# A change to a kernel

A Trainium2 kernel in raw Bass. Each change is traced through the code before it is run; then its result is given, and at the end why.

## The inputs

The reference program's inputs, by name, type and shape:

~~~text
L0_attn_x: float32 [2, 1024, 128]
L0_attn_W_q: float32 [128, 128]
L0_attn_W_k: float32 [128, 128]
L0_attn_W_v: float32 [128, 128]
L0_attn_W_o: float32 [128, 128]
L0_ffn_ln_gamma: float32 [128]
L0_ffn_ln_beta: float32 [128]
L0_ffn_fc1_q: int32 [128, 512]
L0_ffn_fc1_scales: float32 [1, 512]
L0_ffn_fc1_bias: float32 [512]
L0_ffn_fc2_q: int32 [512, 128]
L0_ffn_fc2_scales: float32 [4, 128]
L0_ffn_fc2_bias: float32 [128]
L1_attn_ln_gamma: float32 [128]
L1_attn_ln_beta: float32 [128]
L1_attn_Wq: float32 [128, 128]
L1_attn_bq: float32 [128]
L1_attn_Wk: float32 [128, 128]
L1_attn_bk: float32 [128]
L1_attn_Wv: float32 [128, 128]
L1_attn_bv: float32 [128]
L1_attn_Wo: float32 [128, 128]
L1_attn_bo: float32 [128]
L1_attn_mu: float32 [1, 1, 1, 1]
L1_ffn_w_gate: int32 [384, 128]
L1_ffn_w_up: int32 [384, 128]
L1_ffn_w_down: int32 [128, 384]
L2_attn_norm1_g: float32 [128]
L2_attn_norm1_b: float32 [128]
L2_attn_qkv_w: float32 [384, 128]
L2_attn_proj_w: float32 [128, 128]
L2_attn_proj_b: float32 [128]
L2_attn_norm2_g: float32 [128]
L2_attn_norm2_b: float32 [128]
L2_attn_fc1_w: float32 [512, 128]
L2_attn_fc1_b: float32 [512]
L2_attn_fc2_w: float32 [128, 512]
L2_attn_fc2_b: float32 [128]
L2_ffn_gate_w: float32 [16, 128]
L2_ffn_gate_bias: float32 [16]
L2_ffn_gate_proj: float32 [16, 176, 128]
L2_ffn_up_proj: float32 [16, 176, 128]
L2_ffn_down_proj: float32 [16, 128, 176]
L2_ffn_shared_gate_w: float32 [352, 128]
L2_ffn_shared_up_w: float32 [352, 128]
L2_ffn_shared_down_w: float32 [128, 352]
L3_attn_Wq: float32 [128, 128]
L3_attn_bq: float32 [128]
L3_attn_Wk: float32 [128, 128]
L3_attn_bk: float32 [128]
L3_attn_Wv: float32 [128, 128]
L3_attn_bv: float32 [128]
L3_attn_Wo: float32 [128, 128]
L3_attn_bo: float32 [128]
L3_ffn_Wr: float32 [128, 8]
L3_ffn_br: float32 [8]
L3_ffn_W1: float32 [8, 128, 512]
L3_ffn_b1: float32 [8, 512]
L3_ffn_W2: float32 [8, 512, 128]
L3_ffn_b2: float32 [8, 128]
~~~

## The kernel

This version passes the check below. Parts that the changes do not touch are left out, as marked.

~~~python
import concourse.bass as bass
from concourse import mybir
from contextlib import ExitStack
F32 = mybir.dt.float32
BF16 = mybir.dt.bfloat16
I32 = mybir.dt.int32
ALU = mybir.AluOpType
ACT = mybir.ActivationFunctionType
AX = mybir.AxisListType
P = 128
D = 128
B = 2
S = 1024
TOK = B * S
NT = TOK // P
CH = 512
NC = TOK // CH
TPC = CH // P
H = 16
HD = D // H
HG = 4
NG = B * H // HG
KT = S // P
QH = S // CH
VC = 16
TERMS = 6
ROWS = TERMS * HD
SHIFT = 3
Q_PART = (0, 0, 0, 1, 1, 2)
K_PART = (0, 1, 2, 0, 1, 0)
BF16_BIG = 0xF180
BF16_ONE = 0x3F80
SCORE_SCALE = float(HD) ** -0.5
EPS = 1e-5
# ... lines 35 to 39 left out
COLS = dict(g0=0, b0=1, s1=2, fb1=6, g1=10, bb1=11, bq1=12, bk1=13, mu=14, g2a=15, b2a=16,
            g2b=17, b2b=18, fb2=19, bq3=23, bk3=24, eb1=25, eb2=57)
NCOLS = 65
RW = dict(fc2b=0, bv1=128, bo1=256, pb2=384, fc2b2=512, bkv3=640, bo3=896)
NROWS = 1024
WM = dict(q0=0, qs0=1, k0=2, ks0=3, v0=4, o0=5, q1=6, k1=7, v1=8, o1=9, q2=10, kv2=11, p2=13,
          q3=14, kv3=15, o3=17)
NW = 18
def sandwich(nc, x, w, cols, rows, rope, fc1q, fc2q, s2row, l1int, l2fc, r2w, r2b, moe2, moe2sel,
             r3w, r3b, moe3a, moe3b, consts, out, only=None):
    def on(n):
        return only is None or n == only
    ctx = ExitStack()
    with ctx:
        def sb(name, shape, dt=F32):
            return ctx.enter_context(nc.sbuf_tensor(name, shape, dt))
        def sem(name):
            return ctx.enter_context(nc.semaphore(name))
        X = sb("X", [P, TOK])
        XH = sb("XH", [P, TOK])
        XN = sb("XN", [P, TOK])
        hT = sb("hT", [P, TOK])
        ARENA = sb("ARENA", [P, 32768])
        QS = [sb(f"QS{i}", [P, 2, S], BF16) for i in range(2)]
        KZ = [sb("KZ0", [P, HG, S], BF16)[:, :, :], hT[:, :].bitcast(BF16).rearrange("p (h n) -> p h n", h=HG)]
        Vg = [sb(f"Vg{i}", [P, KT, HG, VC]) for i in range(2)]
        OS = sb("OS", [P, CH])
        NM = [sb(f"NM{i}", [P, HG * KT]) for i in range(2)]
        NR = sb("NR", [P, HG * KT])
        NB = [sb(f"NB{i}", [P, SHIFT, HG * KT], BF16) for i in range(2)]
        MT = sb("MT", [SHIFT * HG * KT, P], BF16)
        R4 = sb("R4", [P, TPC, HG])
        NMU = sb("NMU", [P, 1])
        W = sb("W", [P, NW, D])
        C = sb("C", [P, NCOLS])
        RWS = sb("RWS", [1, NROWS])
# ... lines 76 to 80 left out
        STY, STX = sb("STY", [P, NT * 6]), sb("STX", [P, NT * 6])
        MVY, MVX = sb("MVY", [P, NT, 2]), sb("MVX", [P, NT, 2])
        SDY, SDX, SDK = sb("SDY", [P, NT]), sb("SDX", [P, NT]), sb("SDK", [P, NT])
        RSY, RSX, RSK = sb("RSY", [P, NT]), sb("RSX", [P, NT]), sb("RSK", [P, NT])
        NBY, NBX = sb("NBY", [P, NT]), sb("NBX", [P, NT])
        ZERO = sb("ZERO", [P, 32])
        EPSC = sb("EPSC", [P, 3])
        PS = ctx.enter_context(nc.psum_tensor("PS", [P, 8 * CH], F32))
        def bank(i, a=0, b=CH):
            return PS[:, i * CH + a:i * CH + b]
        Yp = PS[:, 4 * CH:8 * CH]
        Vall = XH
        AT = XN
        def tile(buf, t):
            if isinstance(t, int):
                return buf[:, t * D:(t + 1) * D]
            return buf[:, bass.ds(t * D, D)]
        def chunk(buf, c):
            if isinstance(c, int):
                return buf[:, c * CH:(c + 1) * CH]
            return buf[:, bass.ds(c * CH, CH)]
        def col(name, n=0):
            return C[:, COLS[name] + n:COLS[name] + n + 1]
        def arena(at, n):
            return ARENA[:, at:at + n]
        PB = [arena(2048 * i, 2048).rearrange("p (h q) -> p h q", h=HG) for i in range(3)]
        COS = arena(6144, S)
        SIN = arena(6144 + S, S)
        PARTS = ARENA[:, 24576:24576 + 6144].bitcast(BF16).rearrange("p (m t n) -> p m t n", m=2, t=3)
        TA = arena(14336, CH)
        TB = arena(14336 + CH, CH)
        QF = [arena(30720, CH), arena(30720 + CH, CH)]
        qx = nc.dram_tensor("qx", (B * H, ROWS + SHIFT, S), BF16, kind="Internal").ap()
        kx = nc.dram_tensor("kx", (B * H, ROWS, S), BF16, kind="Internal").ap()
        mx = nc.dram_tensor("mx", (2, SHIFT * HG * KT, P), BF16, kind="Internal").ap()
# ... lines 116 to 135 left out
            def __init__(self, eng, s):
                self.eng, self.s, self.n = eng, s, 0
            def mark(self, ins):
                ins.then_inc(self.s, 1)
                self.n += 1
            def wait(self):
                self.eng.wait_ge(self.s, self.n)
            def link(self, ins):
                self.mark(ins)
                self.wait()
        class Edge:
            def __init__(self, y=None, y0=0, y_at=4, add=None, inner=False, turn=True, eps2=None,
                         keep=False, scale=1.0, bias=None):
                self.y, self.y0, self.y_at, self.add, self.inner = y, y0, y_at, add, inner
                self.turn, self.eps2, self.keep, self.scale, self.bias = turn, eps2, keep, scale, bias
                self.norm_y = y is not None and not inner
                self.n_y, self.n_x = n_edge
                n_edge[0] += NC * self.norm_y
                n_edge[1] += NC * turn
            def stream(self):
                return XH if self.inner else X
        def dve_stats(dve, own, st, mv, src, c):
            for t in range(c * TPC, c * TPC + TPC):
                ins = dve.bn_stats(st[:, t * 6:t * 6 + 6], src(t))
            own.link(ins)
            for t in range(c * TPC, c * TPC + TPC):
                ins = dve.bn_aggr(mv[:, t, :], st[:, t * 6:t * 6 + 6])
            return ins
        def dve_scales(dve, own, mv, sd, rs, nb, c):
            k = slice(c * TPC, c * TPC + TPC)
            own.link(dve.reciprocal(rs[:, k], sd[:, k]))
            return dve.scalar_tensor_tensor(out=nb[:, k], in0=mv[:, k, 0], scalar=-1.0, in1=rs[:, k],
                                            op0=ALU.mult, op1=ALU.mult)
        def dve_edge(dve, own, e):
            def y_stats(c):
                dve.wait_ge(e.y, e.y0 + c + 1)
                if e.add is not None:
                    own.link(dve.scalar_tensor_tensor(out=chunk(XH, c), in0=bank(e.y_at + c), scalar=e.add,
                                                      in1=chunk(XH, c), op0=ALU.mult, op1=ALU.add))
                src = (lambda t: tile(XH, t)) if e.add is not None else (lambda t: tile(Yp, t))
                dve_stats(dve, own, STY, MVY, src, c).then_inc(y_var, 1)
            def y_scales(c):
                dve.wait_ge(y_root, e.n_y + c + 1)
                dve_scales(dve, own, MVY, SDY, RSY, NBY, c).then_inc(y_scale, 1)
            def x_stats(c):
                if e.norm_y:
                    dve.wait_ge(y_norm, e.n_y + c + 1)
                    own.link(dve.tensor_tensor(chunk(X, c), chunk(X, c), chunk(XN, c), ALU.add))
                elif e.inner:
                    dve.wait_ge(e.y, e.y0 + c + 1)
                    own.link(dve.tensor_tensor(chunk(XH, c), chunk(XH, c), bank(e.y_at + c), ALU.add))
                else:
                    dve.wait_ge(x_in[c], 16)
                if e.turn:
                    dve_stats(dve, own, STX, MVX, lambda t: tile(e.stream(), t), c).then_inc(x_var, 1)
            def x_scales(c):
                dve.wait_ge(x_root, e.n_x + c + 1)
                dve_scales(dve, own, MVX, SDX, RSX, NBX, c).then_inc(x_scale, 1)
# ... lines 194 to 209 left out
            def root(sd, mv, c, bias, scale=1.0):
                k = slice(c * TPC, c * TPC + TPC)
                return act.activation(sd[:, k], mv[:, k, 1], ACT.Sqrt, bias=bias, scale=scale)
            def apply(src, rs, nb, c):
                for t in range(c * TPC, c * TPC + TPC):
                    ins = act.activation(tile(XN, t), tile(src, t), ACT.Identity, scale=rs[:, t:t + 1],
                                         bias=nb[:, t:t + 1])
                return ins
            def y_roots(c):
                act.wait_ge(y_var, e.n_y + c + 1)
                root(SDY, MVY, c, EPSC[:, 0:1]).then_inc(y_root, 1)
            def y_apply(c):
                act.wait_ge(y_scale, e.n_y + c + 1)
                apply(Yp if e.add is None else XH, RSY, NBY, c).then_inc(y_norm, 1)
            def x_roots(c):
                act.wait_ge(x_var, e.n_x + c + 1)
                if e.keep:
                    root(SDK, MVX, c, EPSC[:, 0:1])
                if e.eps2 is None:
                    ins = root(SDX, MVX, c, EPSC[:, 0:1])
                else:
                    ins = root(SDX, MVX, c, EPSC[:, e.eps2:e.eps2 + 1], 1.0 + EPS2[e.eps2])
                ins.then_inc(x_root, 1)
            def x_apply(c):
                act.wait_ge(x_scale, e.n_x + c + 1)
                apply(e.stream(), RSX, NBX, c).then_inc(xn_ready, 1)
            def turned(c):
                act.wait_ge(xt_ready, e.n_x + c + 1)
                if e.bias is None:
                    ins = act.activation(chunk(hT, c), bank(c), ACT.Copy)
                else:
                    ins = act.activation(chunk(hT, c), bank(c), ACT.Identity, scale=e.scale, bias=e.bias)
                ins.then_inc(h_ready, 1)
# ... lines 243 to 254 left out
        def pe_edge(pe, e):
            if e.turn:
                for c in range(NC):
                    pe.wait_ge(xn_ready, e.n_x + c + 1)
                    for t in range(c * TPC, c * TPC + TPC):
                        ins = pe.transpose(PS[:, t * D:(t + 1) * D], tile(XN, t), ident[:, :])
                    ins.then_inc(xt_ready, 1)
        A = {}
        BASE = 1
        def sems(L, names):
            for nm in names.split():
                A[L, nm] = sem(f"L{L}_{nm}")
        COMMON = "proj qf rope pads1 part0 res part1 part2 vt vall q_wr ld0 ld1 vg o_sb ot ot_free aT aTs "
        sems(0, COMMON + "a_mm a_red b_mm b_exp pv nm nmt mt m_wr m_ld0 m_ld1")
        sems(1, COMMON + "s_mm s_act mul pv")
        def group_rows(t, g, hh):
            v = t.rearrange("(g p x) r n -> g x r p n", p=2, x=2)
            if isinstance(g, int):
                return v[g, hh]
            return v[bass.ds(g, 1), hh].rearrange("g r p n -> (g r) p n")
        def gcols(buf, g, a, b):
            if isinstance(g, int):
                return buf[:, g * 256 + a:g * 256 + b]
            return buf[:, bass.ds(g * 256 + a, b - a)]
        def group_place(g, qh):
            v = AT[:, :].rearrange("p (b a i g e) -> p b a g i e", b=B, a=QH, i=TPC, g=HG)
            if isinstance(g, int):
                w = v[:, g // HG, qh, g % HG]
            else:
                w = v[:, bass.ds(g // HG, 1), qh, bass.ds(g % HG, 1)].rearrange("p b g i e -> p (b g i) e")
            return w.rearrange("p i (h d) -> p i h d", h=HG)
        def pe_values(pe, L, n_h, vbias):
            pe.wait_ge(h_ready, n_h)
            if vbias is not None:
                pe.wait_ge(cbase, NBASE)
            for t in range(NT):
                dst = PS[:, 4 * CH + t * D:4 * CH + (t + 1) * D]
                ins = pe.matmul(dst, tile(hT, t), W[:, WM[f"v{L}"], :], start=True, stop=vbias is None)
                if vbias is not None:
                    ins = pe.matmul(dst, ones1[:, :], RWS[:, vbias:vbias + D], start=False, stop=True)
                if t % TPC == TPC - 1:
                    ins.then_inc(A[L, "vt"], 1)
        def act_values(act, L):
            dst = Vall[:, :].rearrange("p (b g k e) -> p b g k e", b=B, g=HG, k=KT)
            for c in range(NC):
                act.wait_ge(A[L, "vt"], c + 1)
                k0 = (c % QH) * TPC
                act.activation(dst[:, c // QH, :, k0:k0 + TPC, :],
                               bank(4 + c).rearrange("p (k g e) -> p g k e", k=TPC, g=HG), ACT.Copy)\
                   .then_inc(A[L, "vall"], 1)
        def pool_group_values(pool, L, g, par):
            pool.tensor_copy(Vg[par][:, :, :, 0:HD],
                             gcols(Vall, g, 0, 256).rearrange("p (k h d) -> p k h d", k=KT, h=HG))\
                .then_inc(A[L, "vg"], 1)
        def pe_project(pe, L, mats):
            for c in range(NC):
                if c == 1:
                    pe.wait_ge(A[L, "vall"], NC)
                if c >= 2:
                    pe.wait_ge(A[L, "qf"], 2 * (c - 1))
                for m, name in enumerate(mats):
                    ins = pe.matmul(bank(4 * (c % 2) + m), W[:, WM[name], :], chunk(hT, c),
                                    start=True, stop=True)
                ins.then_inc(A[L, "proj"], 1)
# ... lines 319 to 332 left out
        def act_split_one(act, L, i):
            c, m = divmod(i, 2)
            dst = PARTS[:, m, :, c * CH:(c + 1) * CH]
            act.wait_ge(A[L, "qf"], i + 1)
            act.activation(dst[:, 0], QF[m], ACT.Copy).then_inc(A[L, "part0"], 1)
            act.wait_ge(A[L, "res"], i + 1)
            act.activation(dst[:, 1], QF[m], ACT.Copy).then_inc(A[L, "part1"], 1)
        def act_split(act, L):
            for i in range(2 * NC):
                act_split_one(act, L, i)
        def act_bias_split(act, L):
            for i in range(2 * NC):
                c, m = divmod(i, 2)
                act.wait_ge(A[L, "proj"], c + 1)
                if i >= 2:
                    act.wait_ge(A[L, "part2"], i - 1)
                act.activation(QF[m], bank(4 * (c % 2) + m), ACT.Identity,
                               bias=col(("bq1", "bk1")[m])).then_inc(A[L, "qf"], 1)
                act_split_one(act, L, i)
        def pool_split(pool, L):
            for i in range(2 * NC):
                c, m = divmod(i, 2)
                dst = PARTS[:, m, :, c * CH:(c + 1) * CH]
                pool.wait_ge(A[L, "part0"], i + 1)
                pool.tensor_tensor(QF[m], QF[m], dst[:, 0], ALU.subtract).then_inc(A[L, "res"], 1)
                pool.wait_ge(A[L, "res"], i + 1)
                pool.wait_ge(A[L, "part1"], i + 1)
                pool.tensor_tensor(dst[:, 2], QF[m], dst[:, 1], ALU.subtract)\
                    .then_inc(A[L, "part2"], 1)
        def sp_stack(sp, L, b):
            sp.wait_ge(A[L, "part2"], 2 * QH * (b + 1))
            for m, (dst, parts) in enumerate(((qx, Q_PART), (kx, K_PART))):
                for t, part in enumerate(parts):
                    sp.dma_start(dst[b * H:(b + 1) * H, t * HD:(t + 1) * HD, :],
                                 PARTS[:, m, part, b * S:(b + 1) * S]).then_inc(A[L, "q_wr"], 16)
            sp.wait_ge(A[L, "q_wr"], 16 * 2 * TERMS * (b + 1))
        def sp_stacks(sp, L):
            sp_stack(sp, L, 0)
            sp_load_group(sp, L, 0, 0)
            sp_stack(sp, L, 1)
            sp.wait_ge(A[L, "pads1"], 4)
        def sp_load_group(sp, L, g, par):
            for hh in range(2):
                keys = KZ[par].rearrange("r (p x) n -> r x p n", x=2)[:, hh]
                for dst, rows, src in ((QS[par], ROWS + SHIFT, qx), (keys, ROWS, kx)):
                    sp.dma_start(dst[64 * hh:64 * hh + rows, :, :], group_rows(src, g, hh))\
                      .then_inc(A[L, f"ld{par}"], 16)
        LD = 64
        def pool_key_pads(pool, keys, ready):
            keys = keys.rearrange("r (p x) n -> r x p n", x=2)
            for hh in range(2):
                other = 64 - 64 * hh
                pool.memset(keys[other:other + 64, hh], 0.0).then_inc(ready, 1)
                pool.wait_ge(ready, 2 * hh + 1)
                pool.memset(keys[64 * hh + 32:64 * hh + 64, hh], 1.0).then_inc(ready, 1)
                pool.wait_ge(ready, 2 * hh + 2)
        def act_out(act, L, g, qh, pv):
            act.wait_ge(A[L, "pv"], pv)
            act.wait_ge(A[L, "ot"], BASE + QH * g + qh)
            act.activation(OS[:, :], bank(6), ACT.Copy).then_inc(A[L, "o_sb"], 1)
        def pe_out(pe, L, g, qh):
            pe.wait_ge(A[L, "o_sb"], BASE + QH * g + qh + 1)
            pe.wait_ge(A[L, "ot_free"], BASE + QH * g + qh)
            for i in range(TPC):
                ins = pe.transpose(bank(7, i * P, i * P + P), OS[:, i * P:i * P + P], ident[:, :])
            ins.then_inc(A[L, "ot"], 1)
        def dve_out(dve, own, L, g, qh):
            dve.wait_ge(A[L, "ot"], BASE + QH * g + qh + 1)
            v = bank(7).rearrange("p (i h e) -> p i h e", i=TPC, h=HG)
            dve.reciprocal(R4[:, :, :], v[:, :, :, HD]).then_inc(A[L, "rope"], 1)
            rope0 = 2 * NC if L == 0 else 0
            dve.wait_ge(A[L, "rope"], rope0 + QH * g + qh + 1)
            dve.tensor_tensor(group_place(g, qh),
                              v[:, :, :, 0:HD], R4[:, :, :].unsqueeze(3).broadcast_to([P, TPC, HG, HD]),
                              ALU.mult).then_inc(A[L, "ot_free"], 1)
        def pe_attention_end(pe, L, out_w, bias):
            pe.wait_ge(A[L, "ot_free"], BASE + QH * NG)
            for t in range(NT):
                ins = pe.transpose(PS[:, t * D:(t + 1) * D], tile(AT, t), ident[:, :])
                if t % TPC == TPC - 1:
                    ins.then_inc(A[L, "aT"], 1)
            for t in range(NT):
                if t % TPC == 0:
                    pe.wait_ge(A[L, "aTs"], t // TPC + 1)
                pe_y(pe, t, [(tile(hT, t), W[:, WM[out_w], :])], bias)
        def pe_y(pe, t, pairs, bias, at=4 * CH, ready=None):
            dst = PS[:, at + t * D:at + (t + 1) * D]
            for n, (a, b) in enumerate(pairs):
                ins = pe.matmul(dst, a, b, start=n == 0, stop=bias is None and n == len(pairs) - 1)
            if bias is not None:
                ins = pe.matmul(dst, ones1[:, :], RWS[:, bias:bias + D], start=False, stop=True)
            if t % TPC == TPC - 1:
                ins.then_inc(ready or y_ready, 1)
        def act_attention_end(act, L):
            for c in range(NC):
                act.wait_ge(A[L, "aT"], c + 1)
                act.activation(chunk(hT, c), bank(c), ACT.Copy).then_inc(A[L, "aTs"], 1)
        STEPS = [(0, kt) for kt in range(TPC)] + [(1, kt) for kt in (0, 4, 5, 6, 7, 1, 2, 3)]
        NSTEP = len(STEPS)
        NU = HG * KT
        EXP0, PV0 = 1, 2
        UNITS = [0, 4, 4, 4, 4, 4, 4, 4, 4, 0, 0, 0]
        UNIT0 = [sum(UNITS[:s]) for s in range(NSTEP + 1)]
        TURN_MAX = 10
        TURN0 = 6
        def operands(par, h):
            return QS[par][:, h // 2, :], KZ[par][:, h, :]
        def pe_max_unit(pe, g, par, u):
            h, qt = divmod(u, KT)
            q, k = operands(par, h)
            at = (u % 2) * 2 * CH
            n = (qt + 1) * P
            if not (isinstance(g, int) and g == 0 and u < 2):
                pe.wait_ge(A[0, "a_red"], NU * g + u - 1)
            for lo in range(0, n, CH):
                hi = min(n, lo + CH)
                diag = lo <= qt * P < hi
                ins = pe.matmul(PS[:, at + lo:at + hi], q[:, qt * P:qt * P + P], k[:, lo:hi],
                                start=True, stop=not diag)
                if diag:
                    ins = pe.matmul(PS[:, at + qt * P:at + qt * P + P], identb[:, :], maskA[:, :],
                                    start=False, stop=True)
            ins.then_inc(A[0, "a_mm"], 1)
        def dve_max_unit(dve, g, par, u):
            h, qt = divmod(u, KT)
            at = (u % 2) * 2 * CH
            dve.wait_ge(A[0, "a_mm"], NU * g + u + 1)
            dve.tensor_reduce(out=NM[par][:, u:u + 1], in_=PS[:, at:at + (qt + 1) * P], axis=AX.X,
                              op=ALU.max, negate=True).then_inc(A[0, "a_red"], 1)
        def dve_max_parts(dve, g, par):
            dve.wait_ge(A[0, "a_red"], NU * g + NU)
            dve.tensor_copy(NB[par][:, 0], NM[par][:, :]).then_inc(A[0, "nm"], 1)
            dve.wait_ge(A[0, "nm"], 4 * g + 1)
            dve.tensor_tensor(NR[:, :], NM[par][:, :], NB[par][:, 0], ALU.subtract).then_inc(A[0, "nm"], 1)
            dve.wait_ge(A[0, "nm"], 4 * g + 2)
            dve.tensor_copy(NB[par][:, 1], NR[:, :]).then_inc(A[0, "nm"], 1)
            dve.wait_ge(A[0, "nm"], 4 * g + 3)
            dve.tensor_tensor(NB[par][:, 2], NR[:, :], NB[par][:, 1], ALU.subtract).then_inc(A[0, "nm"], 1)
        NROW = SHIFT * NU
        def pe_max_turn(pe, g, par, outs):
            pe.wait_ge(A[0, "nm"], 4 * g + 4)
            if outs is not None:
                pe.wait_ge(A[0, "ot_free"], BASE + outs)
            pe.transpose(bank(7).bitcast(BF16)[0:NROW, 0:P], NB[par][:, :, :].rearrange("p t n -> p (t n)"),
                         identb[:, :]).then_inc(A[0, "nmt"], 1)
        def act_max_rows(act, g):
            act.wait_ge(A[0, "nmt"], g + 1)
            act.wait_ge(A[0, "m_wr"], BASE + 16 * g)
            act.activation(MT[:, :], bank(7).bitcast(BF16)[0:NROW, 0:P], ACT.Copy)\
               .then_inc(A[0, "mt"], 1)
        def sp_max_rows(sp, g, par):
            sp.wait_ge(A[0, "mt"], g + 1)
            sp.dma_start(mx[par], MT[:, :]).then_inc(A[0, "m_wr"], 16)
            sp.wait_ge(A[0, "m_wr"], BASE + 16 * g + 16)
            v = mx[par].rearrange("(t p x k) q -> x t p (k q)", t=SHIFT, p=2, x=2)
            for hh in range(2):
                sp.dma_start(QS[par][64 * hh + ROWS:64 * hh + ROWS + SHIFT, :, :], v[hh])\
                  .then_inc(A[0, f"m_ld{par}"], 16)
        def pe_scores(pe, g, par, s, heads):
            qh, kt = STEPS[s]
            q0 = max(0, kt * P - qh * CH)
            for h in heads:
                q, k = operands(par, h)
                pe.wait_ge(A[0, "b_exp"], HG * NSTEP * g + HG * s + h - 1 + EXP0)
                diag = kt // TPC == qh
                ins = pe.matmul(bank(4 + h % 2, q0), k[:, kt * P:kt * P + P],
                                q[:, qh * CH + q0:qh * CH + CH], start=True, stop=not diag)
                if diag:
                    ins = pe.matmul(bank(4 + h % 2, q0, q0 + P), identb[:, :], maskB[:, :],
                                    start=False, stop=True)
                ins.then_inc(A[0, "b_mm"], 1)
        def act_weights(act, g, s):
            qh, kt = STEPS[s]
            q0 = max(0, kt * P - qh * CH)
            act.wait_ge(A[0, "pv"], NSTEP * g + s - 2 + PV0)
            for h in range(HG):
                act.wait_ge(A[0, "b_mm"], BASE + HG * NSTEP * g + HG * s + h + 1)
                act.activation(PB[s % 3][:, h, q0:CH], bank(4 + h % 2, q0), ACT.Exp, scale=SCORE_SCALE)\
                   .then_inc(A[0, "b_exp"], 1)
        def pe_weighted(pe, g, par, s):
            qh, kt = STEPS[s]
            q0 = max(0, kt * P - qh * CH)
            pe.wait_ge(A[0, "b_exp"], HG * (NSTEP * g + s + 1) + EXP0)
            if kt == 0:
                pe.wait_ge(A[0, "o_sb"], BASE + QH * g + qh)
                pe.wait_ge(A[0, "vg"], g + 1)
            last = s + 1 in HALF
            for h in range(HG):
                ins = pe.matmul(PS[32 * h:32 * h + VC, 6 * CH + q0:7 * CH], Vg[par][:, kt, h, :],
                                PB[s % 3][:, h, q0:CH], start=kt == 0, stop=last)
            ins.then_inc(A[0, "pv"], 1)
        HALF = [TPC, NSTEP]
        def pe_causal(pe, g, par, i, more):
            pe.wait_ge(A[0, f"m_ld{par}"], 32 * (i + 1))
            for s in range(NSTEP):
                units = list(range(UNIT0[s], UNIT0[s + 1])) if more else []
                if units and units[0] == 0:
                    pe.wait_ge(A[0, f"ld{1 - par}"], LD * (i + 1 + par))
                def unit():
                    if units:
                        pe_max_unit(pe, g + 1, 1 - par, units.pop(0))
                if more and s == TURN_MAX:
                    pe_max_turn(pe, g + 1, 1 - par, QH * g + 1)
                pe_scores(pe, g, par, s, (0, 1))
                unit()
                pe_scores(pe, g, par, s, (2,))
                unit()
                pe_scores(pe, g, par, s, (3,))
                if s:
                    pe_weighted(pe, g, par, s - 1)
                if s == TURN0:
                    pe_out(pe, 0, g, 0)
                while units:
                    unit()
            pe_weighted(pe, g, par, NSTEP - 1)
            if more:
                pe.wait_ge(A[0, "mt"], g + 2)
            pe_out(pe, 0, g, 1)
        def dve_causal(dve, own, g, par, more):
            for s in range(NSTEP):
                if s == TURN0:
                    dve_out(dve, own, 0, g, 0)
                if more:
                    for u in range(UNIT0[s], UNIT0[s + 1]):
                        dve_max_unit(dve, g + 1, 1 - par, u)
            if more:
                dve_max_parts(dve, g + 1, 1 - par)
            dve_out(dve, own, 0, g, 1)
        def act_causal(act, g, more):
            for s in range(NSTEP):
                act_weights(act, g, s)
                if s == TURN0 - 1:
                    act_out(act, 0, g, 0, NSTEP * g + HALF[0] + PV0)
                if more and s == TURN_MAX - 1:
                    act_max_rows(act, g + 1)
            act_out(act, 0, g, 1, NSTEP * g + HALF[1] + PV0)
        def sp_causal(sp, g, par):
            sp.wait_ge(A[0, "b_mm"], BASE + HG * NSTEP * g)
            sp_load_group(sp, 0, g + 1, 1 - par)
            sp_max_rows(sp, g + 1, 1 - par)
        def pool_causal(pool, g, par):
            pool.wait_ge(A[0, "pv"], NSTEP * g + PV0)
            pool_group_values(pool, 0, g + 1, 1 - par)
        def over_groups(eng, step):
            with eng.Fori(0, NG // 2 - 1) as i:
                step(2 * i, 0, i, True)
                step(2 * i + 1, 1, i, True)
            step(NG - 2, 0, NG // 2 - 1, True)
            step(NG - 1, 1, NG // 2 - 1, False)
        NW2 = QH * KT
        NUP = 2 * KT
        NU2 = 4 * NUP
        RING = 8
        LAG = 3
        PV2, MUL2 = KT, RING
        EX = arena(0, NUP * 2 * CH).rearrange("p (k h q) -> p k h q", k=KT, h=HG)
        GR = [arena(NUP * 2 * CH + 2 * CH * i, 2 * CH) for i in range(RING)]
        def unit_no(qh, second, j):
            return NUP * (2 * qh + second) + j
        def pe_pair(pe, g, par, qh, second, j):
            kt, p = divmod(j, 2)
            v = unit_no(qh, second, j)
            at = (v % 3) * 2 * CH
            pe.wait_ge(A[1, "s_act"], NU2 * g + 1 + (v - 2 if v >= 3 else 0))
            for hh in range(2):
                q, k = operands(par, 2 * p + hh)
                ins = pe.matmul(PS[:, at + hh * CH:at + (hh + 1) * CH], k[:, kt * P:kt * P + P],
                                q[:, qh * CH:(qh + 1) * CH], start=True, stop=True)
            ins.then_inc(A[1, "s_mm"], 1)
        def pe_weighted2(pe, g, par, qh, kt):
            pe.wait_ge(A[1, "mul"], MUL2 + 2 * (NW2 * g + KT * qh + kt) + 2)
            if kt == 0:
                pe.wait_ge(A[1, "o_sb"], BASE + QH * g + qh)
                pe.wait_ge(A[1, "vg"], g + 1)
            for h in range(HG):
                ins = pe.matmul(PS[32 * h:32 * h + VC, 6 * CH:7 * CH], Vg[par][:, kt, h, :],
                                EX[:, kt, h, :], start=kt == 0, stop=kt == KT - 1)
            ins.then_inc(A[1, "pv"], 1)
        def pe_first_pass(pe, g, par, qh, last=None):
            for s in range(KT):
                pe_pair(pe, g, par, qh, 0, 2 * s)
                pe_pair(pe, g, par, qh, 0, 2 * s + 1)
                if last and 1 <= s <= LAG:
                    pe_weighted2(pe, *last, KT - LAG + s - 1)
                if last and s == LAG + 2:
                    pe_out(pe, 1, last[0], last[2])
        def pe_second_pass(pe, g, par, qh):
            for s in range(KT):
                pe_pair(pe, g, par, qh, 1, 2 * s)
                pe_pair(pe, g, par, qh, 1, 2 * s + 1)
                if s >= LAG:
                    pe_weighted2(pe, g, par, qh, s - LAG)
        def pe_gated(pe, g, par, i, more):
            pe_second_pass(pe, g, par, 0)
            pe_first_pass(pe, g, par, 1, (g, par, 0))
            pe_second_pass(pe, g, par, 1)
            if more:
                pe.wait_ge(A[1, f"ld{1 - par}"], LD * (i + 1 + par))
                pe_first_pass(pe, g + 1, 1 - par, 0, (g, par, 1))
            else:
                for kt in range(KT - LAG, KT):
                    pe_weighted2(pe, g, par, 1, kt)
                pe_out(pe, 1, g, 1)
        def unit_weights(j):
            kt, p = divmod(j, 2)
            return EX[:, kt, 2 * p:2 * p + 2, :].rearrange("p h q -> p (h q)")
        def act_factor(act, dst, v, exp):
            src = PS[:, (v % 3) * 2 * CH:(v % 3) * 2 * CH + 2 * CH]
            if exp:
                ins = act.activation(dst, src, ACT.Exp, scale=SCORE_SCALE)
            else:
                ins = act.activation(dst, src, ACT.Sigmoid, scale=SCORE_SCALE, bias=NMU[:, :])
            ins.then_inc(A[1, "s_act"], 1)
        def act_first_pass(act, g, qh, last=None):
            for j in range(NUP):
                v = unit_no(qh, 0, j)
                act.wait_ge(A[1, "s_mm"], NU2 * g + v + 1)
                if j % 2 == 0:
                    act.wait_ge(A[1, "pv"], PV2 + NW2 * g + KT * (qh - 1) + j // 2 + 1)
                act_factor(act, unit_weights(j), v, qh == 0)
                if last and j == 2 * (LAG + 1) + 1:
                    act_out(act, 1, *last, PV2 + NW2 * last[0] + KT * (last[1] + 1))
        def act_second_pass(act, g, qh):
            for j in range(NUP):
                v = unit_no(qh, 1, j)
                act.wait_ge(A[1, "s_mm"], NU2 * g + v + 1)
                act.wait_ge(A[1, "mul"], MUL2 + 2 * NW2 * g + NUP * qh + j - RING + 1)
                act_factor(act, GR[j % RING], v, qh == 1)
        def act_gated(act, g, more):
            act_second_pass(act, g, 0)
            act_first_pass(act, g, 1, (g, 0))
            act_second_pass(act, g, 1)
            if more:
                act_first_pass(act, g + 1, 0, (g, 1))
            else:
                act_out(act, 1, g, 1, PV2 + NW2 * g + NW2)
        def dve_gated(dve, own, g):
            for qh in range(QH):
                for j in range(NUP):
                    dve.wait_ge(A[1, "s_act"], NU2 * g + unit_no(qh, 1, j) + 2)
                    w = unit_weights(j)
                    dve.tensor_tensor(w, w, GR[j % RING], ALU.mult).then_inc(A[1, "mul"], 1)
                dve_out(dve, own, 1, g, qh)
        FQ1 = arena(16384, 512).bitcast(I32)
        FQ2 = arena(16896, 512).bitcast(I32)
        FW1 = arena(17408, 512)
        FW2 = arena(17920, 512)
        FS2 = arena(18432, 512)
        HID0 = [arena(19456 + 2048 * i, 2048).rearrange("p (m n) -> p m n", n=CH) for i in range(2)]
        HID4 = [arena(23552 + 2048 * i, 2048).rearrange("p (m n) -> p m n", n=CH) for i in range(2)]
        LI = arena(0, 1152).bitcast(I32)
        LF = arena(1152, 1152)
        L2A = arena(2304, 512)
        L2B = arena(2816, 512)
        R2W = arena(3328, E2)
        R2B = arena(3344, E2)
        R3W = arena(3360, E3)
        R3B = arena(3368, E3)
        HEADM = arena(3376, H)
        BLOCKM = arena(3392, D)
        MG = arena(3584, R2 * P)
        MU = arena(6784, R2 * P)
        MD = arena(9984, R2 * P)
        SEL2 = ARENA[:, 13184:14784].bitcast(BF16)
        M3A = arena(14784, E3 * F3)
        M3B = arena(18880, E3 * F3)
        SEL3 = ARENA[:, 22976:23488].bitcast(BF16)
        WORK = 23552
        def work(at, n):
            return arena(WORK + at, n)
        f0_in = sem("f0_in")
        N_LATE = (1, 3, 4, 3)
        late_in = [sem(f"late_in{i}") for i in range(4)]
        def late(eng, upto):
            for part in range(upto + 1):
                eng.wait_ge(late_in[part], 16 * N_LATE[part])
        def sp_late(sp):
            if on(2):
                sp.wait_ge(A[1, "pv"], NW2 * NG + PV2)
            for part, loads in enumerate((
                    ((LI, l1int),),
                    ((arena(2304, 1024), l2fc), (arena(3328, 48), r2w), (arena(3376, H + D), r2b)),
                    ((MG, moe2[0]), (MU, moe2[1]), (MD, moe2[2]), (SEL2[0:51, :], moe2sel.bitcast(BF16))),
                    ((M3A, moe3a), (M3B, moe3b), (SEL3[0:3 * E3, :], r3w.bitcast(BF16))))):
                for dst, src in loads:
                    sp.dma_start(dst, src).then_inc(late_in[part], 16)
            late(sp, 3)
        YB = {n: NC * sum(1 for m in range(n) if on(m)) for n in range(9)}
        def ffn_sems(n):
            for nm in ("f_w", "f_mm", "f_act"):
                A[n, nm] = sem(f"S{n}_{nm}")
        ffn_sems(1)
        ffn_sems(4)
        def pe_ffn(pe, n, n_h, w1, w2, hid, bias):
            pe.wait_ge(h_ready, n_h)
            def down(c):
                pe.wait_ge(A[n, "f_act"], 4 * c + 4)
                for i in range(TPC):
                    pe_y(pe, TPC * c + i, [(hid[c % 2][:, m, i * P:i * P + P], w2[:, m * D:m * D + D])
                                           for m in range(4)], bias)
            for c in range(NC):
                for m in range(4):
                    if c:
                        pe.wait_ge(A[n, "f_act"], 4 * (c - 1) + m + 1)
                    pe.matmul(bank(m), w1[:, m * P:m * P + P], chunk(hT, c), start=True, stop=True)\
                      .then_inc(A[n, "f_mm"], 1)
                if c:
                    down(c - 1)
            down(NC - 1)
        def act_ffn(act, n, hid, func, scale, bias):
            for c in range(NC):
                if c >= 2:
                    act.wait_ge(y_ready, YB[n] + c - 1)
                for m in range(4):
                    act.wait_ge(A[n, "f_mm"], 4 * c + m + 1)
                    act.activation(hid[c % 2][:, m, :], bank(m), func, bias=bias(m),
                                   scale=scale(m) if scale else 1.0).then_inc(A[n, "f_act"], 1)
        def dve_dequant0(dve):
            dve.wait_ge(f0_in, 48)
            dve.tensor_scalar(FW1, FQ1, 128.0, None, ALU.subtract)
            dve.scalar_tensor_tensor(out=FW2, in0=FQ2, scalar=128.0, in1=FS2, op0=ALU.subtract,
                                     op1=ALU.mult).then_inc(A[1, "f_w"], 1)
        for nm in ("w", "mm", "sg", "mul"):
            A[3, nm] = sem(f"S3_{nm}")
        M3 = 3
        HID3 = [work(1536 * i, 1536).rearrange("p (m n) -> p m n", n=CH) for i in range(2)]
        SG3 = [work(3072 + 512 * i, 512) for i in range(2)]
        def pe_glu(pe, n_h):
            pe.wait_ge(h_ready, n_h)
            pe.wait_ge(A[3, "w"], 1)
            def down(c):
                pe.wait_ge(A[3, "mul"], M3 * c + M3)
                for i in range(TPC):
                    pe_y(pe, TPC * c + i, [(HID3[c % 2][:, m, i * P:i * P + P],
                                            LF[:, 768 + m * D:768 + m * D + D]) for m in range(M3)], None)
# ... lines 768 to 778 left out
        def act_glu(act):
            for n in range(M3 * NC):
                act.wait_ge(A[3, "mm"], n + 1)
                if n >= 2:
                    act.wait_ge(A[3, "mul"], n - 1)
                act.activation(SG3[n % 2], bank(n % 2), ACT.Silu).then_inc(A[3, "sg"], 1)
        def dve_glu(dve):
            for n in range(M3 * NC):
                c, m = divmod(n, M3)
                dve.wait_ge(A[3, "sg"], n + 1)
                if m == 0 and c >= 2:
                    dve.wait_ge(y_ready, YB[3] + c - 1)
                dve.tensor_tensor(HID3[c % 2][:, m, :], SG3[n % 2], bank(2 + n % 2), ALU.mult)\
                   .then_inc(A[3, "mul"], 1)
        NJ = NC + NT // 2
        T1 = [work(512 * i, 512) for i in range(2)]
        T2 = [work(1024 + 512 * i, 512) for i in range(2)]
        QFT = work(2048, TOK)
        KF = work(4096, TOK)
        VF = work(6144, NT * 130).rearrange("p (t e) -> p t e", e=130)
        KVB = [work(8224 + 144 * i, 144) for i in range(2)]
        RD = work(8512, 32)
# ... lines 801 to 803 left out
        def job_view(j, v=0):
            if j < NC:
                return bank(j)
            return bank(4 + (j - NC) % 4).rearrange("p (t e) -> p t e", t=2)[:, :, v * D:v * D + D]
        def as_job(j, buf):
            return buf if j < NC else buf[:, 0:2 * D].rearrange("p (t e) -> p t e", t=2)
# ... lines 810 to 833 left out
        def act_linear(act, n, bias):
            for j in range(NJ):
                act.wait_ge(A[n, "mm"], j + 1)
                if j >= 2:
                    act.wait_ge(A[n, "feat"], j - 1)
                kw = dict(bias=bias) if bias is not None and j < NC else {}
                act.activation(as_job(j, T1[j % 2]), job_view(j), ACT.Exp, **kw)
                act.activation(as_job(j, T2[j % 2]), job_view(j), ACT.Relu, **kw).then_inc(A[n, "exp"], 1)
                if j >= NC:
                    i = j - NC
                    act.activation(VF[:, 2 * i:2 * i + 2, 0:D], job_view(j, 1), ACT.Copy)\
                       .then_inc(A[n, "vf"], 1)
# ... lines 846 to 881 left out
        def act_linear_norm(act, n):
            for c in range(NC):
                act.wait_ge(A[n, "aT"], c + 1)
                act.activation(chunk(hT, c), bank(4 + c), ACT.Copy).then_inc(A[n, "aTs"], 1)
# ... lines 886 to 898 left out
        def pe_linear_plain(pe, n, out_w, bias):
            pe.wait_ge(A[n, "kvb"], B)
            for c in range(NC):
                if c >= 2:
                    pe.wait_ge(A[n, "aTs"], c - 1)
                pe.matmul(bank(2 + c % 2), KVB[c // QH][:, 0:D], chunk(QFT, c), start=True, stop=True)\
                  .then_inc(A[n, "aT"], 1)
            for t in range(NT):
                if t % TPC == 0:
                    pe.wait_ge(A[n, "aTs"], t // TPC + 1)
                pe_y(pe, t, [(tile(hT, t), W[:, out_w, :])], bias)
        def act_linear_plain(act, n):
            for c in range(NC):
                act.wait_ge(A[n, "aT"], c + 1)
                act.activation(chunk(hT, c), bank(2 + c % 2), ACT.Copy).then_inc(A[n, "aTs"], 1)
# ... lines 914 to 932 left out
        def dve_bf16_parts(dve, own, src, dst, rest, e):
            own.link(dve.tensor_copy(dst[:, :, 0, 0:e], src))
            own.link(dve.tensor_tensor(rest, src, dst[:, :, 0, 0:e], ALU.subtract))
            own.link(dve.tensor_copy(dst[:, :, 1, 0:e], rest))
            return dve.tensor_tensor(dst[:, :, 2, 0:e], rest, dst[:, :, 1, 0:e], ALU.subtract)
        def grid(at, e):
            return work(at, NT * e).rearrange("p (t e) -> p t e", e=e)
# ... lines 940 to 943 left out
        CWT = ARENA[:, WORK + 7680:WORK + 8704].bitcast(BF16)
        CWB7 = ARENA[:, WORK + 7168:WORK + 7168 + 192].bitcast(BF16).rearrange("p (t c e) -> p t c e", c=3, e=E3)
        SC5 = grid(5120, E2)
        def pe_logits(pe, n, n_h, w, e):
            pe.wait_ge(h_ready, n_h)
            for t in range(NT):
                ins = pe.matmul(bank(6, t * e, t * e + e), tile(hT, t), w, start=True, stop=True)
            ins.then_inc(A[n, "lg"], 1)
        def pe_turn_weights(pe, n, cwb, rows):
            pe.wait_ge(A[n, "cw"], 1)
            for t in range(NT):
                v = PS[:, 6 * CH:8 * CH].bitcast(BF16)
                ins = pe.transpose(v[0:rows, t * P:t * P + P], cwb[:, t].rearrange("p c e -> p (c e)"),
                                   identb[:, :])
            ins.then_inc(A[n, "cwT"], 1)
        def act_turn_weights(act, n, rows):
            act.wait_ge(A[n, "cwT"], 1)
            for k in range(2):
                ins = act.activation(CWT[0:rows, k * S:k * S + S], bank(6 + k).bitcast(BF16)[0:rows, :], ACT.Copy)
            ins.then_inc(A[n, "cwTs"], 1)
        def dve_route5(dve, own):
            g4 = lambda at: work(at, NT * 4)
            SF, SEL, TMP = grid(5376, E2), grid(5632, E2), grid(5888, E2)
            U1, U2, U3 = grid(6144, E2), grid(6400, E2), grid(6656, E2)
            BEST = work(6912, NT * 8).rearrange("p (t e) -> p t e", e=8)
            GS, GR = work(7040, NT * 4), work(7104, NT * 4)
# ... lines 970 to 1012 left out
        def before(c, r, n):
            return BASE + n * c + (r - 1 if r >= 2 else 0)
        def pe_moe5(pe):
            pe.wait_ge(A[5, "cwTs"], 1)
            def down(c, r):
                pe.wait_ge(A[5, "h"], BASE + R2 * c + r + 1)
                if r == 0:
                    pe.wait_ge(A[5, "ot"], BASE + c)
                pe.matmul(bank(6), MD[:, r * D:r * D + D], HD5[r % 2], start=r == 0, stop=r == R2 - 1)\
                  .then_inc(A[5, "dm"], 1)
# ... lines 1023 to 1036 left out
        def pe_turn_y(pe, src):
            for t in range(NT):
                ins = pe.transpose(PS[:, 4 * CH + t * D:4 * CH + t * D + D], tile(src, t), ident[:, :])
                if t % TPC == TPC - 1:
                    ins.then_inc(y_ready, 1)
        def act_moe5(act):
            with act.Fori(0, NC) as c:
                for r in range(R2):
                    act.wait_ge(A[5, "gm"], R2 * c + r + 1)
                    act.wait_ge(A[5, "t"], before(c, r, R2))
                    act.activation(SG5[r % 2], bank(r % 2), ACT.Silu).then_inc(A[5, "sg"], 1)
                act.wait_ge(A[5, "dm"], BASE + R2 * c + R2)
                act.activation(chunk(OT5, c), bank(6), ACT.Copy).then_inc(A[5, "ot"], 1)
        def dve_moe5(dve):
            with dve.Fori(0, NC) as c:
                for r in range(R2):
                    dve.wait_ge(A[5, "sg"], R2 * c + r + 1)
                    dve.wait_ge(A[5, "um"], R2 * c + r + 1)
                    dve.wait_ge(A[5, "h"], before(c, r, R2))
                    dve.tensor_tensor(TM5[r % 2], SG5[r % 2], bank(4 + r % 2), ALU.mult)\
                       .then_inc(A[5, "t"], 1)
                    dve.wait_ge(A[5, "t"], BASE + R2 * c + r + 1)
                    dve.wait_ge(A[5, "dm"], before(c, r, R2))
                    dve.tensor_tensor(HD5[r % 2], TM5[r % 2], bank(2 + r % 2), ALU.mult)\
                       .then_inc(A[5, "h"], 1)
# ... lines 1062 to 1071 left out
        def dve_route7(dve, own):
            SC, SEL = grid(3072, E3), grid(3200, E3)
            U1, U2, U3 = grid(3328, E3), grid(3456, E3), grid(3584, E3)
            BEST = grid(3712, E3)
            MXS = grid(3840, 2)
# ... lines 1077 to 1095 left out
        def act_route7(act):
            for i in range(2):
                act.wait_ge(A[7, "sc"], i + 1)
                act.activation(work(3072, NT * E3), work(3072, NT * E3), ACT.Exp).then_inc(A[7, "sc2"], 1)
        def pe_moe7(pe):
            pe.wait_ge(A[7, "cwTs"], 1)
            def second(c, m):
                e, k = divmod(m, 4)
                pe.wait_ge(A[7, "ge"], BASE + M7 * c + m + 1)
                if k == 0:
                    pe.wait_ge(A[7, "ye"], before(c, e, E3))
                pe.matmul(bank(4 + e % 2), M3B[:, m * D:m * D + D], HG7[m % 4], start=k == 0, stop=k == 3)\
                  .then_inc(A[7, "w2"], 1)
# ... lines 1109 to 1125 left out
            def out(c, e):
                act.wait_ge(A[7, "w2"], BASE + M7 * c + 4 * e + 4)
                act.wait_ge(A[7, "cb"], before(c, e, E3))
                act.activation(YE7[e % 2], bank(4 + e % 2), ACT.Identity, bias=col("eb2", e))\
                   .then_inc(A[7, "ye"], 1)
# ... lines 1131 to 1165 left out
        def y_of(n):
            if n == 0 or not on(n - 1):
                return {}
            return dict(y=y_ready, y0=YB[n - 1], add={1: 0.5, 4: 1.0}.get(n - 1))
        NEXT = {1: dict(eps2=1, keep=True, scale=col("g0"), bias=col("b0")),
# ... lines 1171 to 1180 left out
        NBASE = 3
# ... lines 1182 to 1210 left out
                def load_next(g, par, i, more):
                    if more:
                        sp.wait_ge(A[1, "pv"], NW2 * g + PV2)
                        sp_load_group(sp, 1, g + 1, 1 - par)
# ... lines 1215 to 1249 left out
                def values_next(g, par, i, more, L=L):
                    if more:
                        n = NSTEP * g + PV0 if L == 0 else NW2 * g + PV2
                        pool.wait_ge(A[L, "pv"], n)
                        pool_group_values(pool, L, g + 1, 1 - par)
# ... lines 1255 to 1438 left out
_OUTS = [((B, S, D), "float32")]
def layout(inputs):
# ... lines 1441 to 1443 left out
    T = lambda a: a.T
# ... lines 1445 to 1501 left out
ORDER = ["x", "w", "cols", "rows", "rope", "fc1q", "fc2q", "s2row", "l1int", "l2fc", "r2w", "r2b", "moe2",
         "moe2sel", "r3w", "r3b", "moe3a", "moe3b", "consts"]
def kernel(**inputs):
# ... lines 1505 to 1511 left out
    for name in ORDER:
# ... lines 1513 to 1517 left out
        args.append(nc.dram_tensor(f"in_{name}", a.shape, _mybir.dt.from_np(a.dtype), kind="ExternalInput").ap())
    for i, (shape, dtype) in enumerate(_OUTS):
        dt = _mybir.dt.from_np(_np.dtype(dtype))
        args.append(nc.dram_tensor(f"out_{i}", shape, dt, kind="ExternalOutput").ap())
# ... lines 1522 to 1525 left out
~~~

## The check

Each version is built for the chip and then run in the instruction-level simulator with its race detector on. The run must end, and the outputs must be finite and agree with the reference within bounds. A version can fail by a data race, a semaphore race, a deadlock, NaN or inf, wrong values, a read of memory that it has not written, or a refusal by the build. The simulator fills memory that was never written with NaN and refuses most reads of bytes that still belong to an earlier tile.

## Change 1, to the kernel above

~~~diff
--- before.py
+++ after.py
@@ -535,11 +535,10 @@
                     pe_max_turn(pe, g + 1, 1 - par, QH * g + 1)
                 pe_scores(pe, g, par, s, (0, 1))
                 unit()
-                pe_scores(pe, g, par, s, (2,))
-                unit()
-                pe_scores(pe, g, par, s, (3,))
                 if s:
                     pe_weighted(pe, g, par, s - 1)
+                unit()
+                pe_scores(pe, g, par, s, (2, 3))
                 if s == TURN0:
                     pe_out(pe, 0, g, 0)
                 while units:
@@ -561,7 +560,7 @@
         def act_causal(act, g, more):
             for s in range(NSTEP):
                 act_weights(act, g, s)
-                if s == TURN0 - 1:
+                if s == TPC:
                     act_out(act, 0, g, 0, NSTEP * g + HALF[0] + PV0)
                 if more and s == TURN_MAX - 1:
                     act_max_rows(act, g + 1)
~~~

### Trace

1. The diff.
- `pe_causal`: `pe_weighted(s-1)` (bank 6; waits `b_exp`, `o_sb`, `vg`; increments `pv`) moves from after head 3 to between heads 1 and 2. Scores of heads 2 and 3 (banks 4 and 5, `b_exp`/`b_mm`) become one call. One of the two middle `unit()` calls (banks 0 to 3, `a_red`/`a_mm`) goes.
- `act_causal`: `act_out` of half 0 (bank 6 to OS; `pv`, `ot`, `o_sb`) moves from after step 5 to after step 4.

2. Constants: TPC=4, NSTEP=12, HALF=[4,12], TURN0=6, EXP0=1, PV0=2. STEPS 0 to 3 are half 0; step 4 is (1, kt=0); then kt=4,5,6,7,1,2,3. Counts below are relative to the group, with the offsets removed. Where the offsets are raised is left out.

3. Can the earlier `pe_weighted` starve? At PE step s it waits for 4s exps, all of step s-1. Those exps need `b_mm` up to head 3 of step s-1, issued in the preceding PE step, and `pv` of s-3, meaning `weighted` up to s-4. For s=1 it needs 4 exps, and `act_weights(0)` needs only step 0 scores. For s=7 it needs 28 exps, and ACT step 6 needs `pv` 4. For s=11 it needs 44, with `pv` 8. All precede it in PE program order.

4. The special case is kt==0. `weighted(4)`, now in PE step 5 before heads 2 and 3, waits `o_sb >= BASE + 2g + 1`, which is `act_out(g,0)`. Would ACT need heads 2 and 3 of step 5 first? With the old ACT position it would have; the new position is after `act_weights(4)`. That call needs scores of step 4 through head 3, all issued in PE step 4. `act_out` then waits `pv` 4, which is `weighted(3)`, issued in PE step 4 before heads 2 and 3. No cycle forms.

5. The other wait of `act_out(g,0)` is `ot >= BASE+2g`, from `pe_out(g-1,1)`, the end of the previous PE group. For g=0 it is the base. `weighted(0)` in step 1 waits `o_sb >= BASE+2g`, from `act_out(g-1,1)`, which needs `pv` 12 of group g-1, issued before this group. Its `vg >= g+1` comes from Pool, which waits only `pv` of 12(g-1) in the loop.

6. Is bank 6 read while written? ACT's copy starts after `weighted(3)` completes through `pv`, and `weighted(4)` starts after `o_sb`. Both orders rest on increments attached to engine instructions, and the Trainium skill's PSUM page says such updates fire on completion. OS: the next write, `act_out(g,1)`, waits `ot` of `pe_out(g,0)`.

7. PB ring: ACT step s waits `pv` s-2, so slot s%3 was read by `weighted(s-3)`. Step 3 waits 1, step 6 waits 4, step 11 waits 9. Earlier issue of `weighted` only helps.

8. Banks 4 and 5: head h of step s waits 4s+h-1 exps. At s=5, head 2 waits 21, so exp head 0 has freed bank 4; head 3 waits 22. ACT does them after `act_out`, which PE has already enabled. The waits sit inside `pe_scores` per head, so merging the calls loses none.

9. Units: steps 1 to 8 have four each. One is popped in the middle, and `while units` pops the other three. The delicate one is step 6, units 20 to 23, where DVE runs `dve_out(g,0)` before reducing unit 20. Unit 20 needs reduces through 18; it precedes `pe_out`. Unit 21 needs reduce 19, done in DVE step 5; unit 22 needs reduce 20, after `pe_out`. Only one unit now precedes `pe_out`, so DVE's wait on `ot` is met. Unit order and bank alternation are unchanged, and the `ld` wait still precedes unit 0.

10. Step 10: `pe_max_turn` waits `nm` and `ot_free`, neither needing later ACT work. ACT finishes `act_weights(9)`, which needs `pv` 7 and scores of step 9, then takes `nmt`. Bank 7 is protected by `ot_free` before the turn and `mt` before `pe_out(g,1)`.

11. Semaphore races: `pv`, `b_mm`, `a_mm` stay incremented by PE, `o_sb` and `b_exp` by ACT, in increasing order. `sp_causal` waits `b_mm` of all of group g-1, unaffected by where `weighted` sits. The last `weighted(11)` and `act_out(g,1)` are unmoved.

12. Values: each accumulation in bank 6 keeps its order and flags (`start` at kt 0, `last` at s=3 and 11). No new operand, shape or storage appears.

13. The riskiest new access is `weighted(4)` overwriting bank 6 ahead of the step 5 scores of heads 2 and 3. It is closed by `pe.wait_ge(A[0, "o_sb"], BASE + QH * g + qh)` together with `if s == TPC:` in ACT. No fault was found, so the forecast is that the check is met.

Verdict before the run: it passes the check (chance of passing: 95 in 100).

### Result

The version passed the check.

## Why change 1 passed

A near version deadlocked:

~~~text
DeadlockException: Deadlock detected!
simulate(): machine quiescent with 7 timeline(s) still parked — deadlock:
  Core 0: PE waits for ACT, ACT waits for PE.
  The program has branches, so an instruction said to be still to come may never run.
  Core 0: PE is stuck at I-994 (EventSemaphore, just before kernel.py:521): L0_o_sb (Sem140) is 1 and must be >= 2. ACT I-5698 (Activation, kernel.py:392) would add 1, but comes 5 instructions after I-5685, where ACT is stuck; 7 more instructions would add to it.
[cut]
~~~

From that version to this one:

~~~diff
--- before.py
+++ after.py
@@ -561,5 +561,5 @@
             for s in range(NSTEP):
                 act_weights(act, g, s)
-                if s == TURN0 - 1:
+                if s == TPC:
                     act_out(act, 0, g, 0, NSTEP * g + HALF[0] + PV0)
                 if more and s == TURN_MAX - 1:
~~~

The risk is `weighted(4)`, the first matmuls of half 1. `pe_weighted` at `kt == 0` waits for `o_sb` at `BASE + QH * g + qh`, which is 2 for g = 0. The change issues it in PE step 5, before `pe_scores(pe, g, par, s, (2, 3))`.

`if s == TPC:` puts `act_out(g, 0)` right after `act_weights(4)`. ACT then needs only step 4 scores, already issued, `pv` 4 from `weighted(3)`, issued in PE step 4, and `ot` from the end of the previous PE group (for g = 0 the base). So `o_sb` reaches 2 without heads 2 and 3 of step 5.

The near version kept `if s == TURN0 - 1:`, so ACT had to finish `act_weights(5)` first. That needs `b_mm` for heads 2 and 3, which PE issues only after the `o_sb` wait. The message shows PE stuck with `L0_o_sb` at 1, needing 2, and the supplying Activation I-5698 five instructions behind the point where ACT is parked. That point, I-5685, is likely the `b_mm` wait for head 2; the message does not name the semaphore.

The rule comes from the code's in-order instruction streams. The original kernel kept the late `act_out` safely because `pe_weighted` followed head 3.

On a chip. No chip run of this version is shown, and a pass in the simulator leaves that open.

The trace in hindsight. The forecast was right. Step 4 decided it, naming the cycle that the near version shows.

Step 1 is false: "One of the two middle `unit()` calls goes". One was removed and one added, so two remain.

Step 9 is false: "One is popped in the middle" and "pops the other three". Two are popped in the middle and two by `while units`. "Only one unit now precedes `pe_out`" is also false: units 20 and 21 do. The step's own counts still close it, since unit 21 needs reduce 19, from DVE step 5, and only unit 22 needs reduce 20, which follows `dve_out(g, 0)`.

The pass settles those doubts for the simulator. Step 2 leans on left-out offset raises.

To carry over. When a matmul that opens a new accumulation half moves ahead of score matmuls on PE, check that the ACT copy releasing its bank does not sit behind ACT work that needs those same scores.
